# A change to a kernel

A Trainium2 kernel in raw Bass. Each change is traced through the code before it is run; then its result is given, and at the end why.

## The inputs

The reference program's inputs, by name, type and shape:

~~~text
L0_attn_x: float32 [16, 512, 128]
L0_attn_sf_w: float32 [128, 128]
L0_attn_sf_b: float32 [128]
L0_attn_mask: float32 [128, 128]
L0_attn_wq: float32 [128, 128]
L0_attn_bq: float32 [128]
L0_attn_wk: float32 [128, 128]
L0_attn_bk: float32 [128]
L0_attn_wv: float32 [128, 128]
L0_attn_bv: float32 [128]
L0_attn_wo: float32 [128, 128]
L0_attn_bo: float32 [128]
L0_attn_ff1_w: float32 [512, 128]
L0_attn_ff1_b: float32 [512]
L0_attn_ff2_w: float32 [128, 512]
L0_attn_ff2_b: float32 [128]
L0_attn_g1: float32 [128]
L0_attn_b1: float32 [128]
L0_attn_g2: float32 [128]
L0_attn_b2: float32 [128]
L0_attn_g3: float32 [128]
L0_attn_b3: float32 [128]
L0_ffn_wg: float32 [32, 128]
L0_ffn_w1: float32 [32, 128, 128]
L0_ffn_w2: float32 [32, 128, 128]
L0_ffn_w3: float32 [32, 128, 128]
L0_ffn_sw1: float32 [128, 128]
L0_ffn_sw2: float32 [128, 128]
L0_ffn_sw3: float32 [128, 128]
~~~

## The kernel

This version passes the check below. Parts that the changes do not touch are left out, as marked.

~~~python
from contextlib import ExitStack
import concourse.bass as bass
from concourse import mybir
FP32 = mybir.dt.float32
BF16 = mybir.dt.bfloat16
I32 = mybir.dt.int32
U32 = mybir.dt.uint32
ALU = mybir.AluOpType
ACT = mybir.ActivationFunctionType
AX = mybir.AxisListType.X
P = 128
NB, SEQ, D = 16, 512, 128
TILES = SEQ // P
NH, DH = 16, 8
FFC = 4
NE, TOPK, GROUPS, TOPG = 32, 4, 8, 4
GE = NE // GROUPS
# ... lines 18 to 25 stand in the diff
NS = len(PARTS_Q)
# ... lines 27 to 37 stand in the diff
        self.n = copies * r + k
        self.par = k % copies
        self.half = r + k // copies
    def shift(self, by):
        return Batch(self.r, self.k + by, self.copies)
    def live(self):
        return not isinstance(self.n, int) or 0 <= self.n < NB
def after(engine, semaphore, value):
    if isinstance(value, int) and value <= 0:
        return
    engine.wait_ge(semaphore, value)
def due(b, slot, at):
    sequence = b.shift(-(at // SLOTS))
    return sequence if at % SLOTS == slot and sequence.live() else None
# ... lines 52 to 55 left out
    for b in range(-2, NB + 4):
        iteration(Batch(0, b))
def build(nc, x, sfT, maskT, wqT, wkT, wvT, woT, ff1T, ff2T, sf_b, bq, bk, bv, bo, ff1_b, ff2_b,
# ... lines 59 to 66 stand in the diff
    y4_v = y4.rearrange("(b t p k) d -> b p t k d", p=P, t=TILES, k=TOPK)
    y4_half = y4.rearrange("(h p c) d -> h p c d", p=P, c=TILES * TOPK // 2)
    xT = nc.dram_tensor("xT", [NB, D, SEQ], FP32, kind="Internal").ap()
    with ExitStack() as ctx:
        place = ctx
        def sb(name, shape, dt=FP32):
            return place.enter_context(nc.sbuf_tensor(name, shape, dt))
        def pair(name, shape, dt=FP32):
            return [sb(f"{name}_{i}", shape, dt) for i in range(2)]
        def sem(name):
            return ctx.enter_context(nc.semaphore(name))
# ... lines 78 to 81 left out
        SW1, SW2, SW3 = sb("SW1", [P, D]), sb("SW2", [P, D]), sb("SW3", [P, D])
        SFB, BV, BO, FF2B = sb("SFB", [P, D]), sb("BV", [P, D]), sb("BO", [P, D]), sb("FF2B", [P, D])
        BQ, BK, BQS = sb("BQ", [P, 1]), sb("BK", [P, 1]), sb("BQS", [P, 1])
        G1, B1, G2, B2 = sb("G1", [P, 1]), sb("B1", [P, 1]), sb("G2", [P, 1]), sb("B2", [P, 1])
        G3, B3, FF1B = sb("G3", [P, 1]), sb("B3", [P, 1]), sb("FF1B", [P, FFC])
        IDENT = sb("IDENT", [P, P])
        CAUSAL = sb("CAUSAL", [P, 2 * P])
# ... lines 89 to 95 stand in the diff
        seq_scope = ExitStack()
        place = seq_scope
        X, X1B, XFB = pair("X", [P, TILES, D]), pair("X1B", [P, TILES, D]), pair("XFB", [P, TILES, D])
        X1 = sb("X1", [P, TILES, D])
        XM = sb("XM", [P, TILES, D])
        XS = sb("XS", [P, TILES, D])
        NORM_C, NORM_D = sb("NORM_C", [P, TILES, D]), sb("NORM_D", [P, TILES, D])
# ... lines 103 to 117 left out
        CTX, CTXT = sb("CTX", [P, TILES, D]), sb("CTXT", [P, SEQ])
        H1 = sb("H1", [P, FFC, SEQ])
        ROWS = pair("ROWS", [P, TILES, ROW])
# ... lines 121 to 137 stand in the diff
        O = ctx.enter_context(nc.psum_tensor("O", [P, 512], FP32))
        LA = ctx.enter_context(nc.psum_tensor("LA", [P, 512], FP32))
        LB = ctx.enter_context(nc.psum_tensor("LB", [P, 512], FP32))
        LC = ctx.enter_context(nc.psum_tensor("LC", [P, 512], FP32))
        first_in, qkv_in, rest_in, filled = sem("first_in"), sem("qkv_in"), sem("rest_in"), [sem(f"filled{i}") for i in range(3)]
        x_in = [sem("x_in0"), sem("x_in1")]
        stack_in = [sem("stack_in0"), sem("stack_in1")]
        rows_sent = [sem("rows_sent0"), sem("rows_sent1")]
        x2_stored = [sem("x2_stored0"), sem("x2_stored1")]
        y4_zeroed = sem("y4_zeroed")
        xT_saved = sem("xT_saved")
        tok_next = sem("tok_next")
        setup_pool, setup_dve, setup_act = sem("setup_pool"), sem("setup_dve"), sem("setup_act")
        stacks_zeroed, sfw_ready, qk_weights = sem("stacks_zeroed"), sem("sfw_ready"), sem("qk_weights")
        dve_slots = sem("dve_slots")
        (xsf_ready, n1_ready, t1_done, n1T_ready, sf_done, x1_ready, x_used, n2_ready, t2_done,
         n2T_ready, q_done, q01_ready, qr_ready, q2_ready, q3_ready, k_done, k01_ready, kr_ready, k2_ready,
         k3_ready, v_done, v_ready) = (sem(n) for n in (
# ... lines 156 to 158 left out
        aggr_done = [sem(f"aggr_done{i}") for i in range(4)]
        eps_added = [sem(f"eps_added{i}") for i in range(4)]
        rstd_ready = [sem(f"rstd_ready{i}") for i in range(4)]
        sc_ready, relu_act, relu_dve = sem("sc_ready"), sem("relu_act"), sem("relu_dve")
# ... lines 163 to 169 left out
            return ATT[hg % 2][:, :, :].rearrange("p s (k q) -> p (s k) q", k=2)[:, :, P:2 * P]
        pv_done, o_saved, ot_done, ctx_ready = sem("pv_done"), sem("o_saved"), sem("ot_done"), sem("ctx_ready")
        (ct_done, ctT_ready, wo_done, xm_ready, xs_ready, n3_ready, t3_done, n3T_ready, ff2_done,
# ... lines 173 to 184 stand in the diff
        first_sp = [(SFT[:, :], sfT), (G1[:, :], g1)]
        first_act = [(MASKT[:, :], maskT), (B1[:, :], b1), (SFB[:, :], sf_b.partition_broadcast(P))]
        qkv_sp = [(H1[:, 0, 0:D], wqT), (G2[:, :], g2), *by_side(BQ, bq), (WV[:, :], wvT)]
        qkv_act = [(H1[:, 1, 0:D], wkT), (B2[:, :], b2), *by_side(BK, bk), (BV[:, :], bv.partition_broadcast(P))]
        rest_sp = [(BO[:, :], bo.partition_broadcast(P)), (FF2B[:, :], ff2_b.partition_broadcast(P)), (WO[:, :], woT),
                   (FF1[:, :], ff1T), (G3[:, :], g3), (FF2[:, :, :], ff2T.rearrange("(c f) d -> f c d", f=P)),
                   (B3[:, :], b3), (FF1B[:, :], ff1_b), (WG[:, :], wgT), (SW1[:, :], sw1), (SW2[:, :], sw2),
# ... lines 192 to 198 stand in the diff
        seq_block = seq_scope.enter_context(nc.Block())
        @seq_block.sync
        def _(sp):
# ... lines 202 to 208 left out
            def iteration(b):
                c, e, nxt = b.shift(1), b.shift(-2), b.shift(2)
                if nxt.live() and not (isinstance(nxt.n, int) and nxt.n == 0):
                    after(sp, x_used, nxt.n - 1)
                    sp.dma_start(X[nxt.par][:, :, :], x_v[bass.ds(nxt.n, 1)].rearrange("o p t d -> (o p) t d")
                                 ).then_inc(x_in[nxt.par], 16)
                if e.live():
                    sp.wait_ge(x2_ready, e.n + 1)
                    sp.dma_start(x2_v[bass.ds(e.n, 1)].rearrange("o p t d -> (o p) t d"),
                                 ROWS[e.par][:, :, 0:D]).then_inc(x2_stored[e.par], 16)
                    sp.wait_ge(x2T_ready, e.n + 1)
                    sp.dma_start(xT[bass.ds(e.n, 1)].rearrange("o d t -> (o d) t"), X2T[:, :]).then_inc(xT_saved, 16)
                if c.live():
# ... lines 222 to 224 left out
                    for part in range(3):
                        for stack, parts, order, ready in (
# ... lines 227 to 229 left out
                            for at in range(NS):
                                if order[at] == part:
# ... lines 232 to 235 left out
                                    ).then_inc(stack_in[c.par], 16)
            run_sequences(iteration)
        @seq_block.gpsimd
        def _(pool):
            nc.gpsimd.memset(IDENT[:, :], 0.0).then_inc(setup_pool, 1)
            nc.gpsimd.memset(CAUSAL[:, :], 1.0).then_inc(setup_pool, 1)
            nc.gpsimd.memset(EARLIER[:, :], 1.0).then_inc(setup_pool, 1)
            nc.gpsimd.memset(NEGHALF[:, :], -0.5).then_inc(setup_pool, 1)
            nc.gpsimd.memset(EPS[:, :], LN_EPS).then_inc(setup_pool, 1)
            nc.gpsimd.memset(ZERO[:, :], 0.0).then_inc(setup_pool, 1)
            nc.gpsimd.memset(STEP[:, :], float(TOPK * SEQ)).then_inc(setup_pool, 1)
            nc.gpsimd.iota(IOTA_I[:, :], pattern=[[1, NE]], base=0, channel_multiplier=0).then_inc(setup_pool, 1)
            nc.gpsimd.iota(TOK_I[:, :], pattern=[[TOPK * P, CT]], base=0, channel_multiplier=TOPK).then_inc(setup_pool, 1)
            pool.wait_ge(setup_pool, 9)
            nc.gpsimd.affine_select(out=IDENT[:, :], in_=IDENT[:, :], compare_op=ALU.not_equal, fill=1.0, base=0,
                                    pattern=[[-1, P]], channel_multiplier=1).then_inc(setup_pool, 1)
# ... lines 252 to 265 stand in the diff
                pool.wait_ge(eps_added[i], b.n + 1)
                nc.gpsimd.tensor_tensor(RSTD[i][:, :], VE[i][:, :], NEGHALF[:, :], ALU.pow
                                        ).then_inc(rstd_ready[i], 1)
            def row_bc(vec):
                return vec[:, :].unsqueeze(1).to_broadcast([P, TILES, D])
            def scatter(f, at):
# ... lines 272 to 278 stand in the diff
                        pool.wait_ge(filled[f.n], 16 * NE)
                pool.indirect_dma_start(
                    out=slots[:, :], out_offset=bass.IndirectOffsetOnAxis(ap=IDX[f.par][:, tile, k:k + 1], axis=0),
                    in_=ROWS[f.par][:, tile, :], in_offset=None, bounds_check=last_slot, oob_is_err=False,
                ).then_inc(rows_sent[f.par], 16)
            def iteration(b):
                for s in range(SLOTS):
                    if c := due(b, s, POOL_AT["rstd0"]):
                        rstd(0, c)
                    if c := due(b, s, POOL_AT["xsf"]):
                        if c.n == 0:
                            pool.wait_ge(first_in, FIRST_IN)
                        pool.wait_ge(x_in[c.par], 16 * (c.half + 1))
# ... lines 292 to 322 left out
                    if d := due(b, s, POOL_AT["rstd2"]):
                        rstd(2, d)
                    if d := due(b, s, POOL_AT["xs"]):
                        pool.wait_ge(xm_ready, d.n + 1)
                        after(pool, x2_ready, d.n)
                        nc.gpsimd.tensor_tensor(XS[:, :, :], XM[:, :, :], XFB[d.par][:, :, :], ALU.add
# ... lines 329 to 360 stand in the diff
            run_sequences(iteration)
        @seq_block.vector
        def _(dve):
# ... lines 364 to 366 left out
            def set_up(n, s):
                if (n, s) == (-2, 18):
                    dve.wait_ge(first_in, FIRST_IN)
                    nc.vector.tensor_tensor(SFW[:, :], SFT[:, :], MASKT[:, :], ALU.mult).then_inc(sfw_ready, 1)
# ... lines 371 to 379 left out
                if (n, s) == (-1, 10):
                    nc.vector.memset(O[:, :], 0.0).then_inc(setup_dve, 1)
                    for i in range(2):
# ... lines 383 to 393 stand in the diff
                for t in range(TILES):
                    last = nc.vector.bn_stats(STATS[i][:, t, :], src[:, t, :])
# ... lines 396 to 423 left out
            def context(b, hg, step):
# ... lines 425 to 433 left out
                nc.vector.tensor_tensor(dst, lc[:, :, :, 0:DH],
                                        RDEN[:, :, :].unsqueeze(3).to_broadcast([P, TILES, 4, DH]),
                                        ALU.mult).then_inc(ctx_ready, 1)
                return None
            def iteration(b):
                for s in range(SLOTS):
# ... lines 440 to 442 left out
                    last, owed = None, False
                    if c := due(b, s, DVE_AT["stats0"]):
                        dve.wait_ge(x_in[c.par], 16 * (c.half + 1))
                        last = stats(0, X[c.par])
                    if c := due(b, s, DVE_AT["norm0"]):
                        after(dve, t2_done, c.n)
                        normalise(0, NORM[0], X[c.par], c).then_inc(n1_ready, 1)
                        owed, last = owed or last is not None, None
                    if c := due(b, s, DVE_AT["x1"]):
# ... lines 452 to 455 left out
                        owed, last = owed or last is not None, None
                    if c := due(b, s, DVE_AT["stats1"]):
                        dve.wait_ge(x1_ready, c.n + 1)
                        last = stats(1, X1)
                    if c := due(b, s, DVE_AT["norm1"]):
                        dve.wait_ge(t1_done, c.n + 1)
                        normalise(1, NORM[1], X1, c).then_inc(n2_ready, 1)
# ... lines 463 to 469 stand in the diff
                            VONE[c.par][:, :, :, 0:DH], LA[:, :].rearrange("p (t h c) -> p t h c", t=TILES, h=NH),
                            BV[:, :].rearrange("p (h c) -> p h c", h=NH).unsqueeze(1).to_broadcast(
                                [P, TILES, NH, DH]), ALU.add).then_inc(v_ready, 1)
                        owed, last = owed or last is not None, None
                    for step, name in enumerate(("den", "rden", "ctx")):
                        for hg in range(4):
                            if q := due(b, s, DVE_AT[name] + 5 * hg):
                                owed, last = owed or last is not None, context(q, hg, step)
                    if d := due(b, s, DVE_AT["xm"]):
# ... lines 479 to 483 left out
                        owed, last = owed or last is not None, None
# ... lines 485 to 487 left out
                    if d := due(b, s, DVE_AT["norm2"]):
                        after(dve, t3_done, d.n)
                        normalise(2, NORM[2], XM, d).then_inc(n3_ready, 1)
                        owed, last = owed or last is not None, None
                    if d := due(b, s, DVE_AT["xf"]):
# ... lines 493 to 496 left out
                        owed, last = owed or last is not None, None
                    if e := due(b, s, DVE_AT["stats3"]):
                        dve.wait_ge(xf_ready, e.n + 1)
                        last = stats(3, XS)
                    if e := due(b, s, DVE_AT["norm3"]):
                        after(dve, rows_sent[e.par], SENT * e.half)
                        after(dve, x2_stored[e.par], 16 * e.half)
                        normalise(3, ROWS[e.par], XS, e).then_inc(x2_ready, 1)
# ... lines 505 to 510 stand in the diff
                    if e := due(b, s, DVE_AT["group_max"]):
# ... lines 512 to 598 stand in the diff
                        if q := due(b, s, DVE_AT[f"aggr{i}"]):
                            aggregate(i)
                            owed, last = owed or last is not None, None
                    if last is None and owed:
                        last = nc.vector.memset(TICK[:, :], 0.0)
                    if last is not None:
# ... lines 605 to 609 left out
        def _(act):
# ... lines 611 to 620 left out
            act.wait_ge(setup_pool, SETUP_POOL)
# ... lines 622 to 642 left out
            def iteration(b):
                for s in range(SLOTS):
                    if (b.n, s) == (0, 0):
                        act.wait_ge(setup_dve, SETUP_DVE)
# ... lines 647 to 649 left out
                    for band, e in fills.get((b.n, s), ()):
                        lo, hi = BANDS[band]
                        act.dma_start(slots_v[e, :, lo:hi, :], FILL[:, lo:hi, :]).then_inc(filled[band], 16)
# ... lines 653 to 670 left out
                    if c := due(b, s, ACT_AT["q_out"]):
# ... lines 672 to 674 left out
                        if p.live():
                            act.wait_ge(stack_in[p.par], STACKED * (p.half + 1))
# ... lines 677 to 705 left out
                    for i in range(FFC):
                        if d := due(b, s, ACT_AT["h1"][i]):
# ... lines 708 to 710 left out
                            nc.scalar.activation(H1[:, i, :], (LB, LC)[i % 2][:, :], ACT.Relu, bias=FF1B[:, i:i + 1]
                                                 ).then_inc(h1_ready, 1)
                    if e := due(b, s, ACT_AT["x2T"]):
                        act.wait_ge(t4_done, e.n + 1)
                        after(act, logits_done, e.n)
# ... lines 716 to 724 stand in the diff
            pe.wait_ge(setup_pool, SETUP_POOL)
            LA_USERS = {"t1": (n1T_ready, 1, 1), "logits": (lg_ready, 1, 1), "sf": (x1_ready, 1, 1),
                        "t2": (n2T_ready, 1, 1), "q": (q01_ready, 1, 1), "k": (k01_ready, 1, 1),
                        "v": (v_ready, 1, 1), "counts": (pos_ready, 1, 1)}
            LB_USERS = {"ct": (ctT_ready, 1, 1), "wo": (xm_ready, 1, 1),
                        "t3": (n3T_ready, 1, 1), "ff2": (xf_ready, 1, 1)}
            LC_USERS = {"t4": (x2T_ready, 1, 1)}
# ... lines 732 to 739 left out
            def bank_read(users, user, sequence):
# ... lines 741 to 743 left out
                for name in others[:1] if not isinstance(sequence.n, int) else others:
                    semaphore, counts, which = users[name]
                    count = done_before(sequence, start, start_of(name))
                    if not isinstance(count, int) or count > 0:
                        pe.wait_ge(semaphore, counts * (count - 1) + which)
# ... lines 749 to 752 left out
            def by_token(psum, srcT, weight, width):
# ... lines 754 to 757 left out
            def scores(b, s):
                hg, j = divmod(s, 5)
                if s == 0:
                    pe.wait_ge(stack_in[b.par], STACKED * (b.half + 1))
# ... lines 762 to 788 left out
            def context(b, hg, key):
                if key == 0:
                    if b.n == 0 and hg == 0:
                        pe.wait_ge(setup_dve, SETUP_DVE)
# ... lines 793 to 806 left out
            def iteration(b):
                for s in range(SLOTS):
# ... lines 809 to 817 left out
                    if c := due(b, s, PE_AT["t1"]):
                        pe.wait_ge(n1_ready, c.n + 1)
                        bank_read(LA_USERS, "t1", c)
                        transposes(LA, lambda t: NORM[0][:, t, :]).then_inc(t1_done, 1)
                    if c := due(b, s, PE_AT["sf"]):
# ... lines 823 to 826 left out
                        by_token(LA, NORMT[0], SFW[:, :], D).then_inc(sf_done, 1)
                    if c := due(b, s, PE_AT["t2"]):
                        pe.wait_ge(n2_ready, c.n + 1)
                        bank_read(LA_USERS, "t2", c)
                        transposes(LA, lambda t: NORM[1][:, t, :]).then_inc(t2_done, 1)
# ... lines 832 to 843 left out
                    if c := due(b, s, PE_AT["v"]):
                        bank_read(LA_USERS, "v", c)
                        by_token(LA, NORMT[1], WV[:, :], D).then_inc(v_done, 1)
# ... lines 847 to 850 left out
                    if d := due(b, s, PE_AT["wo"]):
# ... lines 852 to 855 left out
                        by_token(LB, CTXT, WO[:, :], D).then_inc(wo_done, 1)
# ... lines 857 to 877 left out
                    if e := due(b, s, PE_AT["t4"]):
                        pe.wait_ge(x2_ready, e.n + 1)
                        bank_read(LC_USERS, "t4", e)
                        transposes(LC, lambda t: ROWS[e.par][:, t, 0:D]).then_inc(t4_done, 1)
                    if e := due(b, s, PE_AT["logits"]):
                        pe.wait_ge(x2T_ready, e.n + 1)
                        bank_read(LA_USERS, "logits", e)
                        by_token(LA, X2T, WG[:, :], NE).then_inc(logits_done, 1)
                    if e := due(b, s, PE_AT["counts"]):
                        pe.wait_ge(sel_ready, e.n + 1)
# ... lines 888 to 895 left out
                        last.then_inc(counts_done, 1)
# ... lines 897 to 900 left out
        DEEP, YDEEP = 4, 6
        def ring(name, shape, dt=FP32, n=DEEP):
            return [sb(f"{name}_{i}", shape, dt) for i in range(n)]
# ... lines 904 to 909 stand in the diff
        Y4, RES = ring("Y4", [P, TILES, TOPK, D], FP32, YDEEP), ring("RES", [P, TILES, D], FP32, YDEEP)
        SUMS = 8
        FSTATS, FMV = ring("FSTATS", [P, TILES, 6], FP32, SUMS), ring("FMV", [P, TILES, 2], FP32, SUMS)
        FVE, FRSTD, FSHIFT = (ring(n, [P, TILES], FP32, SUMS) for n in ("FVE", "FRSTD", "FSHIFT"))
        list_in = [sem(f"list_in{i}") for i in range(DEEP)]
        shared_in = [sem("shared_in0"), sem("shared_in1")]
        scattered = [sem(f"scattered{i}") for i in range(DEEP)]
# ... lines 917 to 922 stand in the diff
            sem(n) for n in ("high_ready", "low_ready", "four_ready", "total_done", "fstats_done", "faggr_done", "feps_added",
                             "frstd_ready", "shift_ready", "res_ready"))
        SHARED = -1
        CHUNKS = []
# ... lines 927 to 930 left out
        OWN = [k for k, ch in enumerate(CHUNKS) if ch[0] != SHARED]
# ... lines 932 to 937 left out
        def _(sp):
            for i in range(2):
                sp.wait_ge(rows_sent[i], SENT * NB // 2)
                sp.wait_ge(x2_stored[i], 16 * NB // 2)
            sp.wait_ge(xT_saved, 16 * NB)
            for e in range(NE):
                q = e % DEEP
                after(sp, out_saved, (e - DEEP) * PER + 3)
                sp.dma_start(LIST[q][:, :, :], slots_v[e]).then_inc(list_in[q], 16)
# ... lines 947 to 953 left out
            for q in range(DEEP):
                sp.wait_ge(scattered[q], SCATTERED * NE // DEEP)
# ... lines 956 to 959 left out
        def _(pool):
# ... lines 961 to 974 left out
            def rstd(a):
                q = a % SUMS
                pool.wait_ge(faggr_done, a + 1)
                nc.gpsimd.tensor_tensor(FVE[q][:, :], FMV[q][:, :, 1], EPS[:, :], ALU.add).then_inc(feps_added, 1)
# ... lines 979 to 981 left out
            for b in range(NB + 3):
                if b < NB:
                    y = Y4[b % YDEEP]
                    pool.wait_ge(y_in[b % YDEEP], 16 * (b // YDEEP + 1))
                    nc.gpsimd.tensor_tensor(y[:, :, 2, :], y[:, :, 2, :], y[:, :, 3, :], ALU.add).then_inc(low_ready, 1)
# ... lines 987 to 1018 left out
        def _(dve):
            def destinations(e):
# ... lines 1021 to 1031 stand in the diff
                nc.vector.tensor_tensor(IDS[q][:, :], RANK[r][:, :], LIST[q][:, :, ID_AT], ALU.add
                                        ).then_inc(ids_ready, 1)
            def save(k):
                e, tile0, n = CHUNKS[k]
                dve.wait_ge(ffn_done, k + 1)
                src = OUT_BANK[k % 2][:, 0:n * P].rearrange("p (t d) -> p t d", d=D)
                if e == SHARED:
                    p = k // (2 * PER)
                    dve.wait_ge(shared_in[p % 2], 32 * (p // 2 + 1))
# ... lines 1041 to 1049 stand in the diff
                    destinations(e)
                dve.wait_ge(silu_done, k + 1)
                after(dve, ffn_done, k - 1)
                nc.vector.tensor_tensor(HT[k % 2][:, 0:n * P], SH[k % 2][:, 0:n * P], H3_BANK[k % 2][:, 0:n * P],
                                        ALU.mult).then_inc(ht_ready, 1)
# ... lines 1055 to 1091 left out
        def _(pe):
            def transpose(j):
                e, tile0, n = CHUNKS[OWN[j]]
                if tile0 == 0:
                    pe.wait_ge(list_in[e % DEEP], LISTED * (e // DEEP + 1))
# ... lines 1097 to 1101 left out
            def up(k):
                e, tile0, n = CHUNKS[k]
# ... lines 1104 to 1115 left out
            def down(k):
                e, tile0, n = CHUNKS[k]
# ... lines 1118 to 1172 left out
~~~

## The check

Each version is built for the chip and then run in the instruction-level simulator with its race detector on. The run must end, and the outputs must be finite and agree with the reference within bounds. A version can fail by a data race, a semaphore race, a deadlock, NaN or inf, wrong values, a read of memory that it has not written, or a refusal by the build. The simulator fills memory that was never written with NaN and refuses most reads of bytes that still belong to an earlier tile. The race detector takes semaphore waits and drains, with what follows from them, as order. Queue order serves between TensorE's matmuls and transposes, except in the row-tile case below; on another engine it does not order a compute instruction's write after an earlier compute instruction's read, whatever the distance. It also counts as data races, when nothing orders them, two engines on one PSUM bank and 32-partition quadrant, reads included; two matmuls from different row tiles of one tiling mode into one bank and quadrant; and two Pool instructions in which different Q7 cores both read or both write the same 16 partitions, the cores being counted from each operand's start partition. A wait on an engine's compute instruction covers its earlier compute instructions. Most reads of SBUF or PSUM bytes last written under another tensor's name are refused, padding included.

## Change 1, to the kernel above

~~~diff
--- before.py
+++ after.py
@@ -18,8 +18,8 @@
 NTOK = NB * SEQ
 CAP = int(1.25 * NTOK * TOPK / NE)
 CT = CAP // P
-W_AT, ID_AT = D, D + NE
-ROW = D + NE + 1
+W_AT, ID_AT, SUM_AT = D, D + NE, D + NE + 1
+ROW = D + NE + 2
 SLOTS = 20
 PARTS_Q = (0, 1, 2, 0, 1, 0)
 PARTS_K = (0, 0, 0, 1, 1, 2)
@@ -27,11 +27,12 @@
 SIDES, NH2, DEPTH_S = 2, NH // 2, 8
 DIAGONAL, WIDE, REST = (0, 2), (1, 3), 4
 LN_EPS, SUM_EPS = 1e-5, 1e-9
-PE_AT = {"t1": -18, "sf": -15, "t2": -10, "q": -9, "k": -7, "v": -5, "pv": (5, 6, 7, 7), "by_token": 9, "ct": 27, "wo": 29, "t3": 35, "ff1": (36, 37, 37, 38), "ff2": (41, 41, 42, 42), "t4": 48, "logits": 52, "counts": 67}
+PE_AT = {"t1": -18, "sf": -15, "t2": -10, "q": -9, "k": -7, "v": -5, "pv": (5, 6, 7, 7), "by_token": 9, "ct": 27, "wo": 29, "t3": 35, "ff1": (36, 37, 37, 38), "ff2": (41, 41, 42, 42), "t4": 48, "logits": 52, "counts": 66}
 ACT_AT = {"n1T": -18, "n2T": -10, "q_out": -9, "k_out": -7, "q_part2": -7, "k_part2": -6, "save": 6, "ctT": 28, "n3T": 35, "h1": (36, 37, 37, 38), "x2T": 48, "exp": 55}
-DVE_AT = {"stats0": -23, "aggr0": -22, "norm0": -19, "x1": -15, "stats1": -14, "aggr1": -13, "norm1": -11, "v_out": -3, "den": 9, "rden": 10, "ctx": 11, "xm": 29, "stats2": 31, "aggr2": 32, "norm2": 34, "xf": 42, "stats3": 43, "aggr3": 45, "norm3": 47, "lg": 52, "group_max": 53, "group_top": 54, "group_idx": 55, "ex_sum": 56, "rz": 57, "group_eq": 56, "group_left": 57, "masked": 58, "top": 59, "top_idx": 60, "top_eq": 61, "sel": 64, "pos": 68, "weight_sum": 68, "over": 69, "rws": 70, "chosen": 71, "slots8": 72, "idx": 73}
-POOL_AT = {"xsf": -21, "rstd0": -22, "rstd1": -12, "x1b": -8, "xfb": -8, "q_less1": -8, "k_less1": -6, "q_less2": -6, "k_less2": -5, "rstd2": 32, "xs": 31, "rstd3": 46, "exs": 54, "sw": 58, "wm": 67, "row": 71, "scatter": (73, 74, 74, 75, 77, 77, 78, 78, 78, 79, 80, 81, 82, 83, 84, 85)}
-FAR = 65536.0
+DVE_AT = {"stats0": -23, "aggr0": -22, "norm0": -19, "x1": -15, "stats1": -14, "aggr1": -13, "norm1": -11, "v_out": -3, "den": 9, "rden": 10, "ctx": 11, "xm": 29, "stats2": 31, "aggr2": 32, "norm2": 34, "xf": 42, "stats3": 43, "aggr3": 45, "norm3": 47, "lg": 52, "group_max": 53, "group_top": 54, "group_four": 55, "group_mark": 56, "group_left": 57, "masked": 58, "top": 59, "top_four": 60, "top_mark": 61, "sel": 62, "weight_sum": 63, "row": 64, "pos": 67, "carry": 68, "slots8": 68, "idx": 69}
+POOL_AT = {"xsf": -21, "rstd0": -22, "rstd1": -12, "x1b": -8, "xfb": -8, "q_less1": -8, "k_less1": -6, "q_less2": -6, "k_less2": -5, "rstd2": 32, "xs": 31, "rstd3": 46, "row": 69, "scatter": (73, 74, 74, 75, 77, 77, 78, 78, 78, 79, 80, 81, 82, 83, 84, 85)}
+TAKEN_MARK = float(2 ** 22)
+OUT_OF_REACH = 3e38
 class Batch:
     def __init__(self, r, k, copies=2):
         self.r, self.k, self.copies = r, k, copies
@@ -59,8 +60,8 @@
           g1, b1, g2, b2, g3, b3, wgT, w1, w2, w3, sw1, sw2, sw3, out):
     x_v = x.rearrange("b (t p) d -> b p t d", p=P)
     out_v = out.rearrange("b (t p) d -> b p t d", p=P)
-    slots = nc.dram_tensor("slots", [NE * CAP, ROW], FP32, kind="Internal").ap()
-    slots_v = slots.rearrange("(e c p) r -> e p c r", p=P, c=CT)
+    slots = nc.dram_tensor("slots", [NE * NTOK, ROW], FP32, kind="Internal").ap()
+    slots_v = slots.rearrange("(e n p) r -> e p n r", e=NE, p=P)[:, :, 0:CT, :]
     x2 = nc.dram_tensor("x2", [NTOK, D], FP32, kind="Internal").ap()
     x2_v = x2.rearrange("(b t p) d -> b p t d", p=P, t=TILES)
     y4 = nc.dram_tensor("y4", [NTOK * TOPK, D], FP32, kind="Internal").ap()
@@ -89,7 +90,7 @@
         EARLIER, ALLONE = sb("EARLIER", [P, P], BF16), sb("ALLONE", [P, P], BF16)
         NEGHALF, EPS, ZERO, STEP = (sb(n, [P, TILES]) for n in ("NEGHALF", "EPS", "ZERO", "STEP"))
         IOTA_I = sb("IOTA_I", [P, NE], I32)
-        IOTA_E, SLOT0 = sb("IOTA_E", [P, NE]), sb("SLOT0", [P, NE])
+        IOTA_E = sb("IOTA_E", [P, NE])
         TOK_I, TOK = sb("TOK_I", [P, CT], I32), sb("TOK", [P, CT])
         FILL = sb("FILL", [P, CT, ROW])
         TICK, WARM = sb("TICK", [P, 1]), sb("WARM", [P, TILES])
@@ -121,17 +122,15 @@
         X2T = sb("X2T", [P, SEQ])
         LG, ML = sb("LG", [P, TILES, NE]), sb("ML", [P, TILES, NE])
         GM, GM8 = sb("GM", [P, TILES, GROUPS]), sb("GM8", [P, TILES, 8])
-        GI, IX = sb("GI", [P, TILES, 8], U32), sb("IX", [P, TILES, 8], U32)
-        RMAX, ZSUM, RZ = sb("RMAX", [P, TILES]), sb("ZSUM", [P, TILES]), sb("RZ", [P, TILES])
-        NEG, LEFT = sb("NEG", [P, TILES * GROUPS, TOPG]), sb("LEFT", [P, TILES * GROUPS])
+        GR, KG = sb("GR", [P, TILES, GROUPS]), sb("KG", [P, TILES, GROUPS])
+        RMAX, NRMAX = sb("RMAX", [P, TILES]), sb("NRMAX", [P, TILES])
         M8 = sb("M8", [P, TILES, 8])
-        EQE = sb("EQE", [P, TILES, NE, TOPK])
+        MR = sb("MR", [P, TILES, NE])
         SEL = sb("SEL", [P, TILES + 1, NE], BF16)
-        UNSEL = sb("UNSEL", [P, TILES, NE])
-        EXS, EX, SW, WM = (sb(n, [P, TILES, NE]) for n in ("EXS", "EX", "SW", "WM"))
-        WS, WSE, RWS = sb("WS", [P, TILES]), sb("WSE", [P, TILES]), sb("RWS", [P, TILES])
-        POS, PB, OVER, PO, PV = (sb(n, [P, TILES, NE]) for n in ("POS", "PB", "OVER", "PO", "PV"))
-        CARRY, TOTAL = sb("CARRY", [P, NE]), sb("TOTAL", [P, NE])
+        EXWM, ZW = sb("EXWM", [P, 2, TILES, NE]), sb("ZW", [P, 2, TILES])
+        EX, WM = EXWM[:, 0, :, :], EXWM[:, 1, :, :]
+        PB = sb("PB", [P, TILES, NE])
+        CARRY = sb("CARRY", [P, NE])
         D8 = sb("D8", [P, TILES, 8])
         IDX = pair("IDX", [P, TILES, TOPK], I32)
         SC = ctx.enter_context(nc.psum_tensor("SC", [P, 4, 512], FP32))
@@ -173,12 +172,10 @@
          xf_ready) = (sem(n) for n in ("ct_done", "ctT_ready", "wo_done", "xm_ready", "xs_ready", "n3_ready",
                                        "t3_done", "n3T_ready", "ff2_done", "xf_ready"))
         ff1_done, h1_ready = sem("ff1_done"), sem("h1_ready")
-        (x2_ready, t4_done, x2T_ready, logits_done, lg_ready, rmax_ready, exs_ready, ex_ready, rz_ready,
-         sw_ready, sel_ready, wm_ready, counts_done, pos_ready, carry_ready, rws_ready, row_ready,
-         idx_ready) = (sem(n) for n in (
-            "x2_ready", "t4_done", "x2T_ready", "logits_done", "lg_ready", "rmax_ready", "exs_ready", "ex_ready",
-            "rz_ready", "sw_ready", "sel_ready", "wm_ready", "counts_done", "pos_ready", "carry_ready",
-            "rws_ready", "row_ready", "idx_ready"))
+        (x2_ready, t4_done, x2T_ready, logits_done, lg_ready, nrmax_ready, ex_ready, sel_ready, counts_done,
+         pos_ready, row_ready, id_ready, idx_ready) = (sem(n) for n in (
+            "x2_ready", "t4_done", "x2T_ready", "logits_done", "lg_ready", "nrmax_ready", "ex_ready", "sel_ready",
+            "counts_done", "pos_ready", "row_ready", "id_ready", "idx_ready"))
         def by_side(dst, src):
             return [(dst[SIDES * 32 * i:SIDES * 32 * (i + 1), :],
                      src.rearrange("(d h i) o -> i d h o", d=DH, i=SIDES)[i]) for i in range(SIDES)]
@@ -192,7 +189,7 @@
                    (SW3[:, :], sw3)]
         FIRST_IN, QKV_IN = 16 * len(first_sp + first_act), 16 * len(qkv_sp + qkv_act)
         REST_IN = 16 * len(rest_sp)
-        SETUP_POOL, SETUP_DVE = 15, 7
+        SETUP_POOL, SETUP_DVE = 16, 7
         BANDS = ((0, TILES), (TILES, 2 * TILES), (2 * TILES, CT))
         STACKED = 16 * 2 * NS
         SENT = 16 * TILES * TOPK
@@ -252,14 +249,15 @@
             causal2 = CAUSAL[:, :].rearrange("p (a q) -> p a q", a=2)
             nc.gpsimd.affine_select(out=causal2, in_=causal2, compare_op=ALU.is_ge, fill=0.0, base=0,
                                     pattern=[[0, 2], [1, P]], channel_multiplier=-1).then_inc(setup_pool, 1)
-            nc.gpsimd.affine_select(out=EARLIER[:, :], in_=EARLIER[:, :], compare_op=ALU.is_gt, fill=0.0, base=0,
+            nc.gpsimd.affine_select(out=EARLIER[:, :], in_=EARLIER[:, :], compare_op=ALU.is_ge, fill=0.0, base=0,
                                     pattern=[[1, P]], channel_multiplier=-1).then_inc(setup_pool, 1)
             nc.gpsimd.tensor_copy(IOTA_E[:, :], IOTA_I[:, :]).then_inc(setup_pool, 1)
             nc.gpsimd.tensor_copy(TOK[:, :], TOK_I[:, :]).then_inc(setup_pool, 1)
             pool.wait_ge(setup_pool, 14)
-            nc.gpsimd.tensor_scalar(SLOT0[:, :], IOTA_E[:, :], float(CAP), 1.0, ALU.mult, ALU.add
-                                    ).then_inc(setup_pool, 1)
-            last_slot = pool.to_reg(NE * CAP - 1)
+            nc.gpsimd.affine_select(out=EARLIER[:, :], in_=EARLIER[:, :], compare_op=ALU.not_equal, fill=TAKEN_MARK, base=0,
+                                    pattern=[[-1, P]], channel_multiplier=1).then_inc(setup_pool, 1)
+            nc.gpsimd.tensor_scalar(CARRY[:, :], IOTA_E[:, :], float(NTOK), None, ALU.mult).then_inc(setup_pool, 1)
+            last_slot = pool.to_reg(NE * NTOK - 1)
             def rstd(i, b):
                 pool.wait_ge(aggr_done[i], b.n + 1)
                 nc.gpsimd.tensor_tensor(VE[i][:, :], MV[i][:, :, 1], EPS[:, :], ALU.add).then_inc(eps_added[i], 1)
@@ -272,7 +270,8 @@
                 tile, k = divmod(at, TOPK)
                 if at == 0:
                     pool.wait_ge(idx_ready, f.n + 1)
-                    pool.wait_ge(row_ready, 3 * (f.n + 1))
+                    pool.wait_ge(row_ready, f.n + 1)
+                    pool.wait_ge(id_ready, f.n + 1)
                     nc.gpsimd.tensor_tensor(TOK[:, 0:TILES], TOK[:, 0:TILES], STEP[:, :], ALU.add
                                             ).then_inc(tok_next, 1)
                     if f.n < len(BANDS):
@@ -329,32 +328,13 @@
                                                 ).then_inc(xs_ready, 1)
                     if e := due(b, s, POOL_AT["rstd3"]):
                         rstd(3, e)
-                    if e := due(b, s, POOL_AT["exs"]):
-                        pool.wait_ge(rmax_ready, e.n + 1)
-                        nc.gpsimd.tensor_tensor(EXS[:, :, :], LG[:, :, :],
-                                                RMAX[:, :].unsqueeze(2).to_broadcast([P, TILES, NE]),
-                                                ALU.subtract).then_inc(exs_ready, 1)
-                    if e := due(b, s, POOL_AT["sw"]):
-                        pool.wait_ge(rz_ready, e.n + 1)
-                        nc.gpsimd.tensor_tensor(SW[:, :, :], EX[:, :, :],
-                                                RZ[:, :].unsqueeze(2).to_broadcast([P, TILES, NE]),
-                                                ALU.mult).then_inc(sw_ready, 1)
-                    if e := due(b, s, POOL_AT["wm"]):
-                        pool.wait_ge(sel_ready, e.n + 1)
-                        pool.wait_ge(sw_ready, e.n + 1)
-                        nc.gpsimd.tensor_tensor(WM[:, :, :], SW[:, :, :], SEL[:, 0:TILES, :], ALU.mult
-                                                ).then_inc(wm_ready, 1)
                     if f := due(b, s, POOL_AT["row"]):
-                        pool.wait_ge(rws_ready, f.n + 1)
-                        nc.gpsimd.tensor_tensor(ROWS[f.par][:, :, W_AT:W_AT + NE], WM[:, :, :],
-                                                RWS[:, :].unsqueeze(2).to_broadcast([P, TILES, NE]),
-                                                ALU.mult).then_inc(row_ready, 1)
-                        pool.wait_ge(row_ready, 3 * f.n + 1)
-                        nc.gpsimd.tensor_tensor(ROWS[f.par][:, :, W_AT:W_AT + NE], ROWS[f.par][:, :, W_AT:W_AT + NE],
-                                                UNSEL[:, :, :], ALU.add).then_inc(row_ready, 1)
                         after(pool, tok_next, f.n)
+                        p = f.shift(-2)
+                        if p.live():
+                            pool.wait_ge(rows_sent[p.par], SENT * (p.half + 1))
                         nc.gpsimd.tensor_tensor(ROWS[f.par][:, :, ID_AT], TOK[:, 0:TILES], ZERO[:, :], ALU.add
-                                                ).then_inc(row_ready, 1)
+                                                ).then_inc(id_ready, 1)
                     for at in range(TILES * TOPK):
                         if f := due(b, s, POOL_AT["scatter"][at]):
                             scatter(f, at)
@@ -383,11 +363,11 @@
                         nc.vector.memset(VONE[i][:, :, :, DH:DH + 1], 1.0).then_inc(setup_dve, 1)
                     nc.vector.memset(ALLONE[:, :], 1.0).then_inc(setup_dve, 1)
                     nc.vector.memset(SEL[:, :, :], 0.0).then_inc(setup_dve, 1)
-                    nc.vector.memset(CARRY[:, :], 0.0).then_inc(setup_dve, 1)
                     nc.vector.memset(FILL[:, :, :], 0.0).then_inc(stacks_zeroed, 1)
                 if (n, s) == (-1, 18):
                     dve.wait_ge(stacks_zeroed, 5)
                     dve.wait_ge(setup_pool, SETUP_POOL)
+                    nc.vector.memset(FILL[:, :, SUM_AT], 1.0).then_inc(setup_dve, 1)
                     nc.vector.tensor_scalar(FILL[:, :, ID_AT], TOK[:, :], float(TOPK * NTOK), None, ALU.add
                                             ).then_inc(setup_dve, 1)
             def stats(i, src):
@@ -463,7 +443,7 @@
                         owed, last = owed or last is not None, None
                     if c := due(b, s, DVE_AT["v_out"]):
                         if c.n == 0:
-                            dve.wait_ge(setup_dve, SETUP_DVE - 1)
+                            dve.wait_ge(setup_dve, SETUP_DVE - 2)
                         dve.wait_ge(v_done, c.n + 1)
                         after(dve, pv_done, 4 * (c.n - 1))
                         nc.vector.tensor_tensor(
@@ -505,6 +485,7 @@
                         owed, last = owed or last is not None, None
                     if e := due(b, s, DVE_AT["lg"]):
                         dve.wait_ge(logits_done, e.n + 1)
+                        after(dve, ex_ready, e.n)
                         nc.vector.tensor_copy(LG[:, :, :], LA[:, 0:TILES * NE].rearrange(
                             "p (t e) -> p t e", t=TILES)).then_inc(lg_ready, 1)
                         owed, last = owed or last is not None, None
@@ -512,87 +493,67 @@
                         dve.wait_ge(lg_ready, e.n + 1)
                         nc.vector.tensor_reduce(GM[:, :, :], LG[:, :, :].rearrange(
                             "p t (g m) -> p (t g) m", g=GROUPS), AX, ALU.max)
-                        after(dve, exs_ready, e.n)
-                        nc.vector.tensor_reduce(RMAX[:, :], LG[:, :, :], AX, ALU.max
-                                                       ).then_inc(rmax_ready, 1)
-                        owed, last = owed or last is not None, None
+                        last = nc.vector.tensor_reduce(RMAX[:, :], LG[:, :, :], AX, ALU.max)
                     if e := due(b, s, DVE_AT["group_top"]):
-                        dve.wait_ge(rmax_ready, e.n + 1)
                         for t in range(TILES):
-                            last = nc.vector.max(GM8[:, t, :], GM[:, t, :])
-                    if e := due(b, s, DVE_AT["group_idx"]):
+                            nc.vector.max(GM8[:, t, :], GM[:, t, :])
+                        after(dve, ex_ready, e.n)
+                        nc.vector.tensor_scalar(NRMAX[:, :], RMAX[:, :], -1.0, None, ALU.mult).then_inc(nrmax_ready, 1)
+                        owed, last = True, None
+                    if e := due(b, s, DVE_AT["group_four"]):
+                        last = nc.vector.memset(GM8[:, :, TOPG:8], OUT_OF_REACH)
+                    if e := due(b, s, DVE_AT["group_mark"]):
                         for t in range(TILES):
-                            last = nc.vector.max_index(GI[:, t, :], GM8[:, t, :], GM[:, t, :])
-                    if e := due(b, s, DVE_AT["ex_sum"]):
-                        dve.wait_ge(ex_ready, e.n + 1)
-                        last = nc.vector.tensor_reduce(ZSUM[:, :], EX[:, :, :], AX, ALU.add)
-                    if e := due(b, s, DVE_AT["group_eq"]):
+                            last = nc.vector.match_replace(GR[:, t, :], GM8[:, t, :], GM[:, t, :], OUT_OF_REACH)
+                    if e := due(b, s, DVE_AT["group_left"]):
+                        last = nc.vector.tensor_scalar(KG[:, :, :], GR[:, :, :], OUT_OF_REACH, -1e30, ALU.is_lt, ALU.mult)
+                    if e := due(b, s, DVE_AT["masked"]):
                         last = nc.vector.tensor_tensor(
-                            NEG[:, :, :].rearrange("p (t g) m -> p t g m", t=TILES),
-                            GI[:, :, 0:TOPG].unsqueeze(2).to_broadcast([P, TILES, GROUPS, TOPG]),
-                            IOTA_E[:, 0:GROUPS].unsqueeze(1).unsqueeze(3).to_broadcast([P, TILES, GROUPS, TOPG]),
-                            ALU.not_equal)
-                    if e := due(b, s, DVE_AT["rz"]):
-                        after(dve, sw_ready, e.n)
-                        nc.vector.reciprocal(RZ[:, :], ZSUM[:, :]).then_inc(rz_ready, 1)
-                        owed, last = owed or last is not None, None
-                    if e := due(b, s, DVE_AT["group_left"]):
-                        last = nc.vector.tensor_reduce(LEFT[:, :], NEG[:, :, :], AX, ALU.min)
-                    if e := due(b, s, DVE_AT["masked"]):
-                        last = nc.vector.scalar_tensor_tensor(
-                            out=ML[:, :, :].rearrange("p t (g m) -> p (t g) m", g=GROUPS),
-                            in0=LEFT[:, :].unsqueeze(2).to_broadcast([P, TILES * GROUPS, GE]), scalar=-1e30,
-                            in1=LG[:, :, :].rearrange("p t (g m) -> p (t g) m", g=GROUPS),
-                            op0=ALU.mult, op1=ALU.add)
+                            ML[:, :, :].rearrange("p t (g m) -> p (t g) m", g=GROUPS),
+                            KG[:, :, :].rearrange("p t g -> p (t g)").unsqueeze(2).to_broadcast([P, TILES * GROUPS, GE]),
+                            LG[:, :, :].rearrange("p t (g m) -> p (t g) m", g=GROUPS), ALU.add)
                     if e := due(b, s, DVE_AT["top"]):
                         for t in range(TILES):
                             last = nc.vector.max(M8[:, t, :], ML[:, t, :])
-                    if e := due(b, s, DVE_AT["top_idx"]):
+                    if e := due(b, s, DVE_AT["top_four"]):
+                        last = nc.vector.memset(M8[:, :, TOPK:8], OUT_OF_REACH)
+                    if e := due(b, s, DVE_AT["top_mark"]):
                         for t in range(TILES):
-                            last = nc.vector.max_index(IX[:, t, :], M8[:, t, :], ML[:, t, :])
-                    if e := due(b, s, DVE_AT["top_eq"]):
-                        for t in range(TILES):
-                            last = nc.vector.tensor_tensor(
-                                EQE[:, t, :, :],
-                                IX[:, t, 0:TOPK].unsqueeze(1).to_broadcast([P, NE, TOPK]),
-                                IOTA_E[:, :].unsqueeze(2).to_broadcast([P, NE, TOPK]), ALU.is_equal)
+                            last = nc.vector.match_replace(MR[:, t, :], M8[:, t, :], ML[:, t, :], OUT_OF_REACH)
                     if e := due(b, s, DVE_AT["sel"]):
-                        after(dve, row_ready, 3 * e.n)
                         after(dve, counts_done, e.n)
-                        nc.vector.tensor_reduce(SEL[:, 0:TILES, :], EQE[:, :, :, :], AX, ALU.max
-                                                       ).then_inc(sel_ready, 1)
+                        nc.vector.tensor_scalar(SEL[:, 0:TILES, :], MR[:, :, :], OUT_OF_REACH, None, ALU.is_ge
+                                                ).then_inc(sel_ready, 1)
+                        dve.wait_ge(ex_ready, e.n + 1)
+                        last = nc.vector.scalar_tensor_tensor(out=WM, in0=MR[:, :, :], scalar=OUT_OF_REACH, in1=EX,
+                                                              op0=ALU.is_ge, op1=ALU.mult)
+                    if e := due(b, s, DVE_AT["weight_sum"]):
+                        nc.vector.tensor_reduce(ZW[:, :, :], EXWM[:, :, :, :], AX, ALU.add)
+                        last = nc.vector.scalar_tensor_tensor(
+                            out=ROWS[e.par][:, :, W_AT:W_AT + NE], in0=MR[:, :, :], scalar=OUT_OF_REACH, in1=WM,
+                            op0=ALU.is_lt, op1=ALU.subtract)
+                    if e := due(b, s, DVE_AT["row"]):
+                        nc.vector.scalar_tensor_tensor(
+                            out=ROWS[e.par][:, :, SUM_AT], in0=ZW[:, 0, :], scalar=SUM_EPS, in1=ZW[:, 1, :],
+                            op0=ALU.mult, op1=ALU.add).then_inc(row_ready, 1)
                         owed, last = owed or last is not None, None
                     if f := due(b, s, DVE_AT["pos"]):
                         dve.wait_ge(counts_done, f.n + 1)
-                        nc.vector.tensor_tensor(
-                            POS[:, :, :], LA[:, 0:TILES * NE].rearrange("p (t e) -> p t e", t=TILES),
+                        if f.n == 0:
+                            dve.wait_ge(setup_pool, SETUP_POOL)
+                        last = nc.vector.tensor_tensor(
+                            PB[:, :, :], LA[:, 0:TILES * NE].rearrange("p (t e) -> p t e", t=TILES),
                             CARRY[:, :].unsqueeze(1).to_broadcast([P, TILES, NE]), ALU.add)
-                        nc.vector.tensor_copy(TOTAL[:, :], LA[:, TILES * NE:(TILES + 1) * NE]).then_inc(pos_ready, 1)
+                    if f := due(b, s, DVE_AT["carry"]):
+                        nc.vector.tensor_tensor(CARRY[:, :], LA[:, TILES * NE:(TILES + 1) * NE], CARRY[:, :], ALU.add
+                                                ).then_inc(pos_ready, 1)
                         owed, last = owed or last is not None, None
-                    if f := due(b, s, DVE_AT["weight_sum"]):
-                        dve.wait_ge(wm_ready, f.n + 1)
-                        nc.vector.tensor_scalar(UNSEL[:, :, :], SEL[:, 0:TILES, :], 1.0, None, ALU.subtract)
-                        last = nc.vector.tensor_reduce(WS[:, :], WM[:, :, :], AX, ALU.add)
-                    if f := due(b, s, DVE_AT["over"]):
-                        dve.wait_ge(pos_ready, f.n + 1)
-                        nc.vector.tensor_tensor(CARRY[:, :], CARRY[:, :], TOTAL[:, :], ALU.add)
-                        nc.vector.tensor_scalar(WSE[:, :], WS[:, :], SUM_EPS, None, ALU.add)
-                        nc.vector.tensor_scalar(OVER[:, :, :], POS[:, :, :], float(CAP), FAR, ALU.is_ge, ALU.mult)
-                        last = nc.vector.tensor_tensor(PB[:, :, :], POS[:, :, :],
-                                                       SLOT0[:, :].unsqueeze(1).to_broadcast([P, TILES, NE]),
-                                                       ALU.add)
-                    if f := due(b, s, DVE_AT["rws"]):
-                        after(dve, row_ready, 3 * f.n)
-                        nc.vector.reciprocal(RWS[:, :], WSE[:, :]).then_inc(rws_ready, 1)
-                        last = nc.vector.tensor_tensor(PO[:, :, :], PB[:, :, :], OVER[:, :, :], ALU.add)
-                    if f := due(b, s, DVE_AT["chosen"]):
-                        dve.wait_ge(sel_ready, f.n + 1)
-                        last = nc.vector.tensor_tensor(PV[:, :, :], PO[:, :, :], SEL[:, 0:TILES, :], ALU.mult)
                     if f := due(b, s, DVE_AT["slots8"]):
                         for t in range(TILES):
-                            last = nc.vector.max(D8[:, t, :], PV[:, t, :])
+                            last = nc.vector.max(D8[:, t, :], PB[:, t, :])
                     if f := due(b, s, DVE_AT["idx"]):
-                        nc.vector.tensor_scalar(IDX[f.par][:, :, :], D8[:, :, 0:TOPK], 1.0, None,
+                        after(dve, rows_sent[f.par], SENT * f.half)
+                        nc.vector.tensor_scalar(IDX[f.par][:, :, :], D8[:, :, 0:TOPK], TAKEN_MARK, None,
                                                        ALU.subtract).then_inc(idx_ready, 1)
                         owed, last = owed or last is not None, None
                     for i in range(4):
@@ -716,9 +677,11 @@
                         after(act, xT_saved, 16 * e.n)
                         nc.scalar.copy(X2T[:, :], LC[:, :]).then_inc(x2T_ready, 1)
                     if e := due(b, s, ACT_AT["exp"]):
-                        act.wait_ge(exs_ready, e.n + 1)
-                        after(act, sw_ready, e.n)
-                        nc.scalar.activation(EX[:, :, :], EXS[:, :, :], ACT.Exp).then_inc(ex_ready, 1)
+                        act.wait_ge(nrmax_ready, e.n + 1)
+                        after(act, row_ready, e.n)
+                        for t in range(TILES):
+                            last = nc.scalar.activation(EX[:, t, :], LG[:, t, :], ACT.Exp, bias=NRMAX[:, t:t + 1])
+                        last.then_inc(ex_ready, 1)
             run_sequences(iteration)
         @seq_block.tensor
         def _(pe):
@@ -904,6 +867,7 @@
         W1, W2, W3 = ring("W1", [P, D]), ring("W2", [P, D]), ring("W3", [P, D])
         LIST, OUTB = ring("LIST", [P, CT, ROW]), ring("OUTB", [P, CT, D])
         TAKEN, RANK, IDS = ring("TAKEN", [P, CT, NE], FP32, 2), ring("RANK", [P, CT], FP32, 2), ring("IDS", [P, CT], I32)
+        RSUM, WT = ring("RSUM", [P, CT], FP32, 2), ring("WT", [P, CT])
         XE, SH, HT = pair("XE", [P, SEQ]), pair("SH", [P, SEQ]), pair("HT", [P, SEQ])
         XSH, X2B = pair("XSH", [P, SEQ]), pair("X2B", [P, TILES, D])
         ZX = sb("ZX", [P, NB, TILES, D])
@@ -917,6 +881,7 @@
         (tr_done, xe_ready, h_done, silu_done, ht_ready, ffn_done, out_saved, taken_ready, rank_ready, ids_ready) = (
             sem(n) for n in ("tr_done", "xe_ready", "h_done", "silu_done", "ht_ready", "ffn_done", "out_saved",
                              "taken_ready", "rank_ready", "ids_ready"))
+        rsum_ready, wt_ready = sem("rsum_ready"), sem("wt_ready")
         y_in = [sem(f"y_in{i}") for i in range(YDEEP)]
         out_stored = [sem(f"out_stored{i}") for i in range(YDEEP)]
         (high_ready, low_ready, four_ready, total_done, fstats_done, faggr_done, feps_added, frstd_ready, shift_ready, res_ready) = (
@@ -1021,11 +986,15 @@
                 q, r, later = e % DEEP, e % 2, NE - 1 - e
                 dve.wait_ge(list_in[q], LISTED * (e // DEEP + 1))
                 after(dve, scattered[q], SCATTERED * (e // DEEP))
+                nc.vector.reciprocal(RSUM[r][:, :], LIST[q][:, :, SUM_AT]).then_inc(rsum_ready, 1)
+                dve.wait_ge(rsum_ready, e + 1)
+                nc.vector.scalar_tensor_tensor(out=WT[q][:, :], in0=LIST[q][:, :, W_AT + e], scalar=-1.0,
+                                               in1=RSUM[r][:, :], op0=ALU.mult, op1=ALU.mult).then_inc(wt_ready, 1)
                 if later == 0:
                     nc.vector.tensor_copy(IDS[q][:, :], LIST[q][:, :, ID_AT]).then_inc(ids_ready, 1)
                     return
                 nc.vector.tensor_scalar(TAKEN[r][:, :, 0:later], LIST[q][:, :, W_AT + e + 1:W_AT + NE], 0.0, None,
-                                        ALU.is_ge).then_inc(taken_ready, 1)
+                                        ALU.is_le).then_inc(taken_ready, 1)
                 dve.wait_ge(taken_ready, e + 1)
                 nc.vector.tensor_reduce(RANK[r][:, :], TAKEN[r][:, :, 0:later], AX, ALU.add).then_inc(rank_ready, 1)
                 dve.wait_ge(rank_ready, e + 1)
@@ -1041,9 +1010,10 @@
                     nc.vector.tensor_tensor(ZX[:, p, tile0:tile0 + n, :], src, X2B[p % 2][:, tile0:tile0 + n, :],
                                             ALU.add).then_inc(out_saved, 1)
                 else:
+                    dve.wait_ge(wt_ready, e + 1)
                     nc.vector.tensor_tensor(
                         OUTB[e % DEEP][:, tile0:tile0 + n, :], src,
-                        LIST[e % DEEP][:, tile0:tile0 + n, W_AT + e].unsqueeze(2).to_broadcast([P, n, D]), ALU.mult
+                        WT[e % DEEP][:, tile0:tile0 + n].unsqueeze(2).to_broadcast([P, n, D]), ALU.mult
                     ).then_inc(out_saved, 1)
             for k, (e, tile0, n) in enumerate(CHUNKS):
                 if e != SHARED and tile0 == 0:
~~~

### Trace

1. The hunks in order.
   - Constants: `SUM_AT` added, `ROW` 161 to 162. Tables: counts moves 67 to 66, routing slots move, and marks 2^22 and 3e38 are new.
   - `slots`: 32*8192 rows, with `slots_v` cut to CT=10 blocks.
   - Buffers: SLOT0, EQE, POS and others go; GR, KG, MR, NRMAX, EXWM, ZW come.
   - Semaphores: old routing ones go; `nrmax_ready` and `id_ready` are new. SETUP_POOL becomes 16.
   - Pool setup: EARLIER diagonal, CARRY base. Scatter waits change. Pool routing work moves to DVE.
   - DVE setup: CARRY memset out, FILL[SUM_AT] in. `v_out` waits SETUP_DVE-2.
   - DVE routing is rewritten. ACT exp becomes four instructions with bias.
   - Second phase: RSUM, WT, `rsum_ready`, `wt_ready`, `is_le`, and WT in `save`.

2. Setup counts.
   - Pool: nine, then IDENT 10, CAUSAL 11, EARLIER 12, copies 13 and 14, second EARLIER 15, CARRY 16. This equals SETUP_POOL. `pool.wait_ge(setup_pool, 14)` orders both new instructions after EARLIER and IOTA_E.
   - DVE: O 1, VONE 2 and 3, ALLONE 4, SEL 5, FILL sum 6, FILL id 7.
   - `v_out` at -3 is (b=-1, s=17), before set_up's (-1, 18). Only 5 increments exist by then, and the wait is 7-2=5. Does it hang? No; the constant was moved correctly.

3. Position arithmetic.
   - EARLIER[p,q] is 1 for q>p and 2^22 on the diagonal, which bf16 holds exactly. The counts matmul therefore yields prior count + 2^22 if selected.
   - The body of counts is left out. SEL's extra block is zeroed and never rewritten, so a diagonal applied to it adds nothing to the total.
   - CARRY starts at e*8192, at most 253952, and stays below 262144. Marked values lie below 2^23, exact in fp32.
   - Unmarked values stay below 2^22, so `max` puts the four chosen first, and subtracting TAKEN_MARK gives e*8192+pos, at most 262143 = `last_slot`.

4. Overflow. Formerly positions from 1280 up were pushed out of bounds. Now they land in rows 1280 to 8191 of the same expert.
   - `slots_v` is "(e n p)" with n=64 cut to 10 blocks, so those rows are never loaded.
   - Bands 0-4, 4-8, 8-10 still cover all loaded rows. Batch 0 reaches at most position 511, inside band 0; batches 1 and 2 wait on the next bands.
   - FILL is written in all 162 columns before ACT's SETUP_DVE wait.

5. Do the DVE slots order each chain? The slot-start lines 440-442 are left out. The printed tail gives a slot an increment through `last`, or through TICK when `owed`. An instruction with its own semaphore alone in a slot gets none, so each such place needs a look.
   - lg (52): group_max waits `lg_ready`.
   - group_max now sets `last`, so dropping `rmax_ready` is covered.
   - group_top sets `owed` to True outright, so the four unmarked `max` writes are covered by TICK.
   - 55 to 61 each set `last`.
   - sel: SEL has its semaphore, and WM follows as `last`.
   - weight_sum: `last` follows the ZW reduction.
   - row (64): consumers wait `row_ready`.
   - pos sets `last`; carry at 68 is followed in the same slot by slots8, which sets `last`; idx has `idx_ready`.
   
   Within one slot no instruction reads another's result: slots8 reads PB from 67, carry touches only CARRY and LA.

6. Selection values.
   - `match_replace` gets out, values to replace, data, immediate. GM8 holds four tops and four 3e38, which match nothing in the logits. Exactly four of GM's eight become 3e38, ties included.
   - KG is 0 for kept groups and -1e30 otherwise; ML follows; MR marks four experts.
   - `is_ge OUT_OF_REACH` compares a stored 3e38 with the same fp32 immediate. The Trainium skill says an instruction immediate is fp32, so both round alike.
   - Masked entries all near -1e30 cannot enter the top four, since 16 experts remain.

7. EX and LG across engines.
   - ACT waits `nrmax_ready` e+1, which covers lg and NRMAX. It waits `row_ready` e.n before overwriting EX, covering batch e-1's ZW reduction.
   - DVE waits `ex_ready` e.n before rewriting LG and NRMAX, and `ex_ready` e+1 before reading EX at 62. The increment sits on the fourth activation and covers all four.
   - Is there a cycle? nrmax at 54 precedes exp at 55, which precedes sel at 62; row of e-1 falls at relative 44. None.

8. LA bank. counts moves to slot 6, after sf at slot 5 and before t2 at slot 10.
   - pos reads LA at slot 7, carry at slot 8, and `pos_ready` now rides on carry, the last reader. LA_USERS already names it.
   - The inner lines of bank_read are partly left out; the printed ones wait on each other user's semaphore.
   - sel at 62 precedes counts at 66, and `after(dve, counts_done, e.n)` guards SEL. CARRY's first read waits SETUP_POOL.

9. ROWS, IDX and TOK.
   - norm3 at 47 waits `rows_sent` for the earlier batch of that parity, which covers the later W_AT and SUM_AT writes.
   - Pool's ID write no longer waits for the DVE in its own slot, now that `rws_ready` is gone. Is it a race against scatters of f-2? `rows_sent[p.par], SENT * (p.half + 1)` orders it after them.
   - IDX gains `SENT * f.half`, the same count: for f=2, 1*SENT.
   - Scatter waits `idx_ready`, `row_ready` and `id_ready`, each f.n+1, so all 162 columns are written. TOK advances after `id_ready`, and the next ID write waits `tok_next`.

10. Weights. A chosen column holds 0-ex, an unchosen one 1-0. SUM is eps*Z + chosen sum, so -1*(-ex)/SUM equals the earlier (ex/Z)/(sum/Z+eps). `is_le 0` counts chosen later experts even when ex underflows to -0. Padding has weight 0, sum 1, and still counts as taken, as formerly with `is_ge`.

11. Second phase.
    - RSUM: `rsum_ready` e+1 orders the read. Reuse by e+2 follows `taken_ready` of e, which covers the earlier WT instruction.
    - WT has four copies. e+4 starts after `list_in`, whose load waits `out_saved` (e*PER+3), the guard that `save`'s former read of LIST needed too. PER's definition is left out.
    - `save` waits `wt_ready` e+1, incremented by `destinations(e)` earlier on the same queue, so no cycle.
    - Every new LIST read precedes its saves.

12. Operands. NRMAX[:, t:t+1] is a [P,1] bias. carry takes one PSUM input and one SBUF input. Pool touches only SBUF. FILL, ROWS and LIST grow by small amounts while EQE and others leave.

13. No fault stands. The riskiest new access is Pool's ID_AT write without the old DVE chain, covered by the `rows_sent` wait for f-2; next is the DVE reading EX, closed by `ex_ready`. The remaining doubt lies in left-out slot and bank bookkeeping and the 3e38 comparison. The forecast is a pass.

Verdict before the run: it passes the check (chance of passing: 80 in 100).

### Result

The version passed the check. It also gave the right result on a Trainium2 chip.

## Why change 1 passed

A near version deadlocked:

~~~text
DeadlockException: Deadlock detected!
simulate(): machine quiescent with 23 timeline(s) still parked — deadlock:
  Core 0: DVE waits for an instruction of its own.
  Core 0: DVE is stuck at I-1494 (EventSemaphore, just before kernel.py:449): setup_dve (Sem118) is 5 and must be
~~~

From that version to this one:

~~~diff
--- before.py
+++ after.py
@@ -444,5 +444,5 @@
                     if c := due(b, s, DVE_AT["v_out"]):
                         if c.n == 0:
-                            dve.wait_ge(setup_dve, SETUP_DVE - 1)
+                            dve.wait_ge(setup_dve, SETUP_DVE - 2)
                         dve.wait_ge(v_done, c.n + 1)
                         after(dve, pv_done, 4 * (c.n - 1))
~~~

The place most easily broken is a wait whose literal offset counts setup increments. `v_out` stands at -3, so for `c.n == 0` it runs at (b = -1, s = 17).

By then `set_up` at (-1, 10) has issued five increments of `setup_dve`: O, two VONE, ALLONE and SEL. The change removes the CARRY memset, formerly the sixth there, and adds a FILL[SUM_AT] memset at (-1, 18). SETUP_DVE stays 7, but now two increments, not one, come after `v_out` in DVE program order. `dve.wait_ge(setup_dve, SETUP_DVE - 2)` asks for 5 and is met.

The near version kept `SETUP_DVE - 1`, which is 6. The message says "DVE waits for an instruction of its own" and shows `setup_dve` at 5. Its required value is cut off; by the differing line it is 6. The sixth increment sits behind the wait on the same engine, so it can never issue. In the kernel before the change the same `- 1` held because CARRY's memset supplied the sixth increment at slot 10.

The deciding rule comes from the code's increment count and the message. The Trainium skill's PSUM page adds that the VectorE queue is strict FIFO.

The trace in hindsight. The forecast was right. Step 2 decided it: five increments exist at (-1, 17), and 7-2=5. It tested exactly the line in which the near version differs, although step 13 named other accesses as the riskiest. No trace step that bears on the result is false. Step 10 has one slip: a chosen column whose ex underflows holds 0-0, which is +0 and not -0, and `is_le` counts it all the same. Steps 3 (counts body), 5 (slot starts), 8 (bank_read) and 11 (PER) rested partly on left-out lines. The run settles the doubts that step 13 left open, for the simulator: slot ordering, bank bookkeeping, and the 3e38 comparison. The chip run independently gave the right result.

To carry over. When a change moves or replaces a setup instruction that increments a semaphore, recount for every wait with a constant offset how many increments precede it in program order, even if the total is unchanged. An engine waiting for an increment from its own later instruction never proceeds.
